# A change to a kernel

A Trainium2 kernel in raw Bass. Each change is traced through the code before it is run; then its result is given, and at the end why.

## The inputs

From the reference program:

~~~python
kernel_name = 'mk_hybrid_d1_jaxref_r8_e1bbb4'
~~~

The reference program's inputs, by name, type and shape:

~~~text
L0_attn_a_x: float32 [4, 512, 128]
L0_attn_a_Wq: float32 [128, 128]
L0_attn_a_bq: float32 [128]
L0_attn_a_Wk: float32 [128, 128]
L0_attn_a_bk: float32 [128]
L0_attn_a_Wv: float32 [128, 128]
L0_attn_a_bv: float32 [128]
L0_attn_a_Wo: float32 [128, 128]
L0_attn_a_bo: float32 [128]
L0_attn_b_Wqkv_w: float32 [3072, 128]
L0_attn_b_Wqkv_b: float32 [3072]
L0_attn_b_Wo_w: float32 [128, 1024]
L0_attn_b_Wo_b: float32 [128]
L0_attn_b_ghost: float32 [16]
L0_ffn_W_r: float32 [128, 128]
L0_ffn_W_k: float32 [128, 128]
L0_ffn_W_v: float32 [128, 128]
L0_ffn_mu_r: float32 [128]
L0_ffn_mu_k: float32 [128]
~~~

## The kernel

This version passes the check below. Parts that the changes do not touch are left out, as marked.

~~~python
from contextlib import ExitStack
import concourse.bass as bass
from concourse import mybir
F32 = mybir.dt.float32
F32R = mybir.dt.float32r
BF16 = mybir.dt.bfloat16
ALU = mybir.AluOpType
ACT = mybir.ActivationFunctionType
AX_X = mybir.AxisListType.X
P = 128
B = 4
S = 512
TILES = S // P
EPS = 1e-5
FLOAT_MAX = 3.0e38
HEADS = 16
HD_A = P // HEADS
GROUP = 4
GROUPS = HEADS // GROUP
BLK = GROUP * HD_A
SCALE_A = HD_A ** -0.5
STEPS = B * GROUPS
SEGS = 8
# ... lines 24 to 27 left out
HD_B = 64
PAIRS = HEADS // 2
SCALE_B = HD_B ** -0.5
CAUSAL = TILES * (TILES + 1) // 2 * P
ROW_AT = [P * i * (i + 1) // 2 for i in range(TILES + 1)]
SQ = 32
QUADS = P // SQ
SLOTS = 13
RUN = 2 * SLOTS * SQ
BLOCKS_IN = 16 * QUADS * QUADS
def nth(b, per, n):
    return max(b * per + n, 0)
LN_ORDER = [(0, b) for b in range(B)] + [(1, 0), (1, 1), (2, 0), (1, 2), (2, 1), (1, 3), (2, 2), (3, 0), (2, 3), (3, 1)] \
    + [(3, 2), (3, 3)]
LN_AT = {key: n for n, key in enumerate(LN_ORDER)}
class Chip:
# ... lines 44 to 47 left out
    def sems(self, *names):
        return [self.ctx.enter_context(self.nc.semaphore(n)) for n in names]
def memory(c):
    c.ps = c.ctx.enter_context(c.nc.psum_tensor("ps", [P, 8, 512], F32))
    c.x_res = c.sb("x_res", [P, B * TILES, P])
    c.ident = c.sb("ident", [P, P])
# ... lines 54 to 58 left out
    c.zero = c.sb("zero", [P, 1])
    c.minus_one = c.sb("minus_one", [P, 1])
    c.ln_carry = c.sb("ln_carry", [P, 1])
# ... lines 62 to 78 left out
    c.ghost = c.sb("ghost", [P, HEADS])
# ... lines 80 to 83 left out
    c.stats = c.sb("stats", [P, TILES, 6])
    c.mean_var = c.sb("mean_var", [P, TILES, 2])
# ... lines 86 to 99 left out
    c.a_tok = c.sb("a_tok", [P, TILES, P])
    c.a_chan = c.sb("a_chan", [P, S])
    c.xt = c.sb("xt", [P, S + 1])
    c.v_b = c.sb("v_b", [P, TILES, HEADS * HD_B])
    c.neg_max_b = c.sb("neg_max_b", [P, HEADS, TILES])
    c.sum_b = c.sb("sum_b", [P, HEADS, TILES])
    c.den_b = c.sb("den_b", [P, 2, TILES])
    c.inv_b = c.sb("inv_b", [P, 4, 2, TILES])
def semaphores(c):
    c.x0_loaded, c.ident_loaded, c.bias_loaded, c.bva_loaded = c.sems(
        "x0_loaded", "ident_loaded", "bias_loaded", "bva_loaded")
    c.ka_loaded, c.qa_loaded, c.va_loaded, c.x_loaded, c.boa_loaded, c.woa_loaded = c.sems(
        "ka_loaded", "qa_loaded", "va_loaded", "x_loaded", "boa_loaded", "woa_loaded")
    c.wb_loaded, c.later_loaded, c.out_stored = c.sems("wb_loaded", "later_loaded", "out_stored")
    c.ident_high, = c.sems("ident_high")
    c.w_hi, c.w_lo, c.set_const, c.wb_scaled, c.wb_high, c.wb_low = c.sems(
        "w_hi", "w_lo", "set_const", "wb_scaled", "wb_high", "wb_low")
    c.ln_stats, c.ln_mean, c.ln_eps, c.ln_rstd, c.ln_xn, c.ln_turned = c.sems(
        "ln_stats", "ln_mean", "ln_eps", "ln_rstd", "ln_xn", "ln_turned")
    c.xn_hi_ok, c.xn_lo_ok, c.x_bias = c.sems(
        "xn_hi_ok", "xn_lo_ok", "x_bias")
    c.n_ps, c.n_free, c.t_ps, c.t_free, c.oa_ps, c.oa_sb, c.oa_inv = c.sems(
        "n_ps", "n_free", "t_ps", "t_free", "oa_ps", "oa_sb", "oa_inv")
    c.ka_low, c.ka_ok, c.qa_low, c.qa_ok, c.m_hi, c.m_lo = c.sems(
        "ka_low", "ka_ok", "qa_low", "qa_ok", "m_hi", "m_lo")
    c.vb_ps, c.vb_ok, c.qb_ps, c.qb_hi, c.qb_lo, c.kb_ps = c.sems(
        "vb_ps", "vb_ok", "qb_ps", "qb_hi", "qb_lo", "kb_ps")
    c.kb_hi, c.kb_lo, c.s_ps, c.s_max, c.s_exp = c.sems(
        "kb_hi", "kb_lo", "s_ps", "s_max", "s_exp")
# ... lines 129 to 134 stand in the diff
    c.xt_ok, c.dx_ok, c.xr_ok, c.xk_ok, c.r_ps, c.k_ps = c.sems(
        "xt_ok", "dx_ok", "xr_ok", "xk_ok", "r_ps", "k_ps")
    c.r_tanh, c.k_relu, c.kact_ok, c.v_ps, c.gated_ok, c.f_added = c.sems(
        "r_tanh", "k_relu", "kact_ok", "v_ps", "gated_ok", "f_added")
def raw_weights(c):
# ... lines 140 to 143 left out
def first_loads_sync(c, sp, d):
    raw_ka, raw_qa, raw_va = raw_weights(c)
    sp.dma_start(c.x_res[:, 0:TILES, :], d["x"][0].rearrange("(t p) d -> p t d", p=P)).then_inc(c.x0_loaded, 16)
    sp.dma_start(raw_ka, d["wka"]).then_inc(c.ka_loaded, 16)
    sp.dma_start(raw_qa, d["wqa"]).then_inc(c.qa_loaded, 16)
    sp.dma_start(raw_va, d["wva"]).then_inc(c.va_loaded, 16)
    sp.dma_start(c.bva[:], d["bva"].partition_broadcast(P)).then_inc(c.bva_loaded, 16)
    sp.dma_start(c.boa[:], d["boa"].partition_broadcast(P)).then_inc(c.boa_loaded, 16)
    sp.dma_start(c.woa[:], d["woa"]).then_inc(c.woa_loaded, 16)
    for b in range(1, B):
        sp.dma_start(c.x_res[:, b * TILES:(b + 1) * TILES, :],
                     d["x"][b].rearrange("(t p) d -> p t d", p=P)).then_inc(c.x_loaded, 16)
def first_loads_scalar(c, act, d):
    act.dma_start(c.ident[:], d["ident"]).then_inc(c.ident_loaded, 16)
    for dst, src in ((c.bka[:], d["bka"]), (c.low_mask[:], d["low_mask"]), (c.bqa[:], d["bqa"])):
        act.dma_start(dst, src).then_inc(c.bias_loaded, 16)
def set_constants(c, pool):
    pool.memset(c.minus_half[:], -0.5).then_inc(c.set_const, 1)
    pool.memset(c.eps[:], EPS).then_inc(c.set_const, 1)
    pool.memset(c.zero[:], 0.0).then_inc(c.set_const, 1)
# ... lines 164 to 173 left out
def later_loads(c, sp, d):
    n = 0
    for dst, src in ((c.v_b[:].rearrange("p t n -> p (t n)")[:, 0:3 * HEADS * HD_B], d["wb"]),
                     (c.causal_mask[:, S - P:S], d["causal"]), (c.bqkb[:], d["bqkb"])):
        sp.dma_start(dst, src).then_inc(c.wb_loaded, 16)
    for dst, src in ((c.wr[:], d["wr"]), (c.wk[:], d["wk"]), (c.wv[:], d["wv"]), (c.mu[:], d["mu"]),
# ... lines 180 to 182 left out
        sp.dma_start(dst, src).then_inc(c.later_loaded, 16)
        n += 16
    sp.wait_ge(c.later_loaded, n)
def scale_later_weights(c, pool):
# ... lines 187 to 190 left out
    pool.tensor_scalar(raw[:, 0:n_q], raw[:, 0:n_q], SCALE_B, None, ALU.mult).then_inc(c.wb_scaled, 1)
    pool.tensor_scalar(c.bqkb[:, 0, :], c.bqkb[:, 0, :], SCALE_B, None, ALU.mult).then_inc(c.wb_scaled, 1)
    pool.memset(c.causal_mask[:, 0:S - P], 0.0).then_inc(c.wb_scaled, 1)
# ... lines 194 to 202 left out
def ln_statistics(c, dve, l, b):
    k = LN_AT[(l, b)]
    for t in range(TILES):
        dve.bn_stats(c.stats[:, t, :], c.x_res[:, bass.ds(b * TILES + t, 1), :]
                     .rearrange("p a d -> p (a d)")).then_inc(c.ln_stats, 1)
    dve.wait_ge(c.ln_eps, k)
    dve.wait_ge(c.ln_stats, nth(k, TILES, TILES))
    if k > 0:
        dve.wait_ge(c.ln_xn, TILES * k)
    dve.memset(c.ln_carry[:], 0.0)
    for t in range(TILES):
        dve.bn_aggr(c.mean_var[:, t, :], c.stats[:, t, :]).then_inc(c.ln_mean, 1)
def ln_normalise(c, dve, l, b):
# ... lines 216 to 218 left out
    for t in range(TILES):
        dve.tensor_scalar(c.xn[:, t, :], c.x_res[:, bass.ds(b * TILES + t, 1), :]
                          .rearrange("p a d -> p (a d)"), c.mean_var[:, t, 0:1], c.rstd[:, t:t + 1],
                          ALU.subtract, ALU.mult).then_inc(c.ln_xn, 1)
def ln_pool(c, pool, l, b):
    k = LN_AT[(l, b)]
    pool.wait_ge(c.ln_mean, nth(k, TILES, TILES))
    pool.tensor_tensor(c.var_eps[:], c.mean_var[:, :, 1], c.eps[:], ALU.add).then_inc(c.ln_eps, 1)
    pool.wait_ge(c.ln_eps, k + 1)
    pool.wait_ge(c.ln_xn, nth(k, TILES, 0))
    pool.tensor_tensor(c.rstd[:], c.var_eps[:], c.minus_half[:], ALU.pow).then_inc(c.ln_rstd, 1)
def ln_tensor(c, pe, l, b, bank):
    k = LN_AT[(l, b)]
    for t in range(TILES):
        pe.wait_ge(c.ln_xn, nth(k, TILES, t + 1))
        mm = pe.transpose(c.ps[:, bank, t * P:(t + 1) * P], c.xn[:, t, :], c.ident[:])
    mm.then_inc(c.ln_turned, 1)
# ... lines 236 to 240 left out
def add_bias(c, pool, l, b, bias):
    pool.wait_ge(c.ln_xn, TILES * (LN_AT[(l, b)] + 1))
    x_b = c.x_res[:, bass.ds(b * TILES, TILES), :]
    pool.tensor_tensor(x_b, x_b, bias[:].rearrange("p (a d) -> p a d", a=1).broadcast_to([P, TILES, P]),
                       ALU.add).then_inc(c.x_bias, 1)
class Mixing:
    def __init__(self, c, f, b):
        self.c, self.b, self.l, self.k = c, b, 2 * f + 1, f * B + b
        self.f, self.ln = f, LN_AT[(2 * f + 1, b)]
        if self.k < 2:
            flat, first = c.probs[:].rearrange("p s n -> p (s n)"), 10 * CAUSAL
        else:
            flat, first = c.v_a[:].rearrange("p b t h d -> p (b t h d)"), 0
        self.dx, self.xr, self.xk, self.gated, self.relu_k, self.k_act, self.tanh_r = \
            [flat[:, first + n * S:first + (n + 1) * S] for n in range(7)]
    def turn_input(self, pe, bank):
        pe.wait_ge(self.c.r_tanh, self.k)
        ln_tensor(self.c, pe, self.l, self.b, bank)
    def keys(self, pe, bank):
        c, k = self.c, self.k
        pe.wait_ge(c.gated_ok, k)
        pe.wait_ge(c.xk_ok, k + 1)
        pe.matmul(c.ps[:, bank, :], c.wk[:], self.xk, start=True, stop=True).then_inc(c.k_ps, 1)
    def receptance(self, pe, bank, shared=False):
        c, k = self.c, self.k
        pe.wait_ge(c.xt_ok, k + 1)
        pe.wait_ge(c.xr_ok, k + 1)
        if shared:
            pe.wait_ge(c.kact_ok, k + 1)
        for t in range(TILES):
            tok = slice(t * P, (t + 1) * P)
            mm = pe.matmul(c.ps[:, bank, tok], self.xr[:, tok], c.wr[:], start=True, stop=True)
        mm.then_inc(c.r_ps, 1)
    def values(self, pe, bank, shared=False):
        c, k = self.c, self.k
        pe.wait_ge(c.kact_ok, k + 1)
        if shared:
            pe.wait_ge(c.r_tanh, k + 1)
        for t in range(TILES):
            tok = slice(t * P, (t + 1) * P)
            mm = pe.matmul(c.ps[:, bank, tok], self.k_act[:, tok], c.wv[:], start=True, stop=True)
        mm.then_inc(c.v_ps, 1)
    def statistics(self, dve):
        if self.f == 0:
            dve.wait_ge(self.c.n_free, n_done("W", self.b))
        else:
            dve.wait_ge(self.c.b_added, self.b + 1)
        ln_statistics(self.c, dve, self.l, self.b)
    def normalise(self, engine):
        ln_normalise(self.c, engine, self.l, self.b)
    def reciprocal(self, pool):
        ln_pool(self.c, pool, self.l, self.b)
# ... lines 293 to 311 left out
    def squared(self, engine):
# ... lines 313 to 315 left out
        engine.tensor_tensor(self.k_act, self.relu_k, self.relu_k, ALU.mult).then_inc(c.kact_ok, 1)
    def rectify(self, act, bank):
        c, k = self.c, self.k
        act.wait_ge(c.k_ps, k + 1)
        act.wait_ge(c.kact_ok, k)
        act.activation(self.relu_k, c.ps[:, bank, :], ACT.Relu).then_inc(c.k_relu, 1)
# ... lines 322 to 326 left out
    def gate(self, dve, bank):
        c, k = self.c, self.k
        dve.wait_ge(c.r_tanh, k + 1)
        dve.wait_ge(c.v_ps, k + 1)
        dve.wait_ge(c.f_added, k)
        dve.scalar_tensor_tensor(out=self.gated, in0=self.tanh_r, scalar=1.0, in1=c.ps[:, bank, :],
                                 op0=ALU.add, op1=ALU.mult).then_inc(c.gated_ok, 1)
    def add(self, dve):
        c, k = self.c, self.k
        dve.wait_ge(c.gated_ok, k + 1)
        x_b = c.x_res[:, self.b * TILES:(self.b + 1) * TILES, :]
        dve.scalar_tensor_tensor(out=x_b, in0=self.gated.rearrange("p (t d) -> p t d", t=TILES),
                                 scalar=0.5, in1=x_b, op0=ALU.mult, op1=ALU.add).then_inc(c.f_added, 1)
    def keep_input(self, act, bank):
        c, k = self.c, self.k
        act.wait_ge(c.ln_turned, self.ln + 1)
        act.wait_ge(c.xr_ok, k)
        act.activation(c.xt[:, 1:S + 1], c.ps[:, bank, :], ACT.Copy).then_inc(c.xt_ok, 1)
    def receive(self, act, bank):
        c, k = self.c, self.k
        act.wait_ge(c.r_ps, k + 1)
        act.wait_ge(c.gated_ok, k)
        act.activation(self.tanh_r, c.ps[:, bank, :], ACT.Tanh, scale=0.5).then_inc(c.r_tanh, 1)
    def store(self, sp, out):
        sp.wait_ge(self.c.f_added, self.k + 1)
        sp.dma_start(out[self.b].rearrange("(t p) d -> p t d", p=P),
                     self.c.x_res[:, self.b * TILES:(self.b + 1) * TILES, :]).then_inc(self.c.out_stored, 16)
# ... lines 354 to 392 left out
def attention(c, d, out):
    nc, ps = c.nc, c.ps
    LAST = STEPS - 1
    ALL = B * PAIRS
    UNITS_OF_PAIR = 2 * TILES
    flat = c.probs[:].rearrange("p s n -> p (s n)")
    mix = [Mixing(c, f, b) for f in range(2) for b in range(B)]
# ... lines 400 to 415 left out
    def turned_of(s, i):
# ... lines 417 to 419 left out
        at = n % SEGS
# ... lines 421 to 423 left out
    def p_rows(i):
        return flat[:, 0:2 * CAUSAL].rearrange("p (a n) -> p a n", a=2)[:, :, ROW_AT[i]:ROW_AT[i + 1]]
    def squares(n):
        at = 2 * CAUSAL + (n % 2) * QUADS * RUN
        return flat[:, at:at + QUADS * RUN].rearrange("p (g r) -> p g r", g=QUADS)
    def turned(n):
        if n % 3 == 2:
            wide = c.q_stack[:].rearrange("p s n -> p (s n)").bitcast(F32)
            return wide[:, 0:QUADS * RUN].rearrange("p (g r) -> p g r", g=QUADS)
        at = 2 * CAUSAL + (2 + n % 3) * QUADS * RUN
        return flat[:, at:at + QUADS * RUN].rearrange("p (g r) -> p g r", g=QUADS)
    def blocks_in(n):
        return c.odd_in if n % 2 else c.even_in
    def out_at(n):
        return c.a_chan[:] if n % 2 else c.o_sb[:]
    inv_chan = c.pre[:, 1, :]
    def exchange(engine, n, g, parts=range(4)):
        engine.wait_ge(c.squares_ok, UNITS_OF_PAIR * (n + 1))
        wait(engine, c.ob_ps, n - 2)
        for h in parts:
            engine.dma_start(turned(n)[SQ * h:SQ * (h + 1), g, :], squares(n)[SQ * g:SQ * (g + 1), h, :])\
                  .then_inc(blocks_in(n), 16)
    VALUE_STEPS = (0, 1, 2, 4)
    OUT_STEP = 3
    def values_before(n):
        b, p = divmod(n, PAIRS)
        return 2 * TILES * b + 2 * sum(1 for v in VALUE_STEPS if v < p)
# ... lines 451 to 458 stand in the diff
        return v % TILES, v % (2 * TILES) // TILES
    def wait(engine, sem, count):
        if count > 0:
            engine.wait_ge(sem, count)
    with nc.Block() as block:
        @block.tensor
        def _(pe):
            def n_slot(*key):
                if key in N_LAST:
                    pe.wait_ge(c.n_free, N_AT[key])
                elif N_AT[key] >= 3:
                    pe.wait_ge(c.n_free, N_AT[key] - 2)
                return ps[:, n_bank(key), :]
            def t_slot(*key):
                if T_AT[key] >= 4:
# ... lines 474 to 476 left out
                    elif before[0] == "F":
                        pe.wait_ge(c.xt_ok, 1)
# ... lines 479 to 490 left out
            def project_values(b):
                out = n_slot("V", b)
                for t in range(TILES):
                    tok = slice(t * P, (t + 1) * P)
                    mm = three_passes(pe, out[:, tok], (c.xn_hi[:, tok], c.xn_lo[:, tok]), (c.wva_hi[:], c.wva_lo[:]))
                mm.then_inc(c.n_ps, 1)
            def turn_input(b):
                t_slot("LN", b)
                ln_tensor(c, pe, 0, b, t_bank(("LN", b)))
            def segment(s, i):
                turned = turned_of(s, i)
                for a in range(2):
# ... lines 503 to 510 left out
                    if turned is not None:
                        n, g, j, kt = turned
# ... lines 513 to 517 left out
            def turn_maxima(g):
# ... lines 519 to 521 left out
                for qt in range(TILES):
                    mm = pe.matmul(out[:, qt * P:(qt + 1) * P],
                                   c.max_cols[:, qt, :, :].rearrange("p j r -> p (j r)"), c.ident_r[:],
                                   start=False, stop=qt == TILES - 1)
                mm.then_inc(c.t_ps, 1)
            def times_values(g, kt):
# ... lines 528 to 532 left out
                pe.wait_ge(c.t_free, t_done("T", SEGS * g + 2 * kt + 1, 1))
                for j in range(GROUP):
                    mm = pe.matmul(ps[BLK * j:BLK * (j + 1), 7, :],
                                   c.v_a[:, b % 2, kt, GROUP * (g % GROUPS) + j, :], probs(j, kt),
                                   start=(kt == 0), stop=(kt == TILES - 1))
                mm.then_inc(c.oa_ps, 1)
            def turn_output(g):
                pe.wait_ge(c.oa_sb, g + 1)
                out = n_slot("O", g)
                for qt in range(TILES):
                    mm = pe.transpose(out[:, qt * P:(qt + 1) * P], c.o_sb[:, qt * P:(qt + 1) * P], c.ident[:])
                mm.then_inc(c.n_ps, 1)
            def turn_batch(b):
                pe.wait_ge(c.n_free, n_done("O", GROUPS * b + GROUPS - 1))
                out = ps[:, t_bank(("A", b)), :] if b == B - 1 else t_slot("A", b)
                for t in range(TILES):
                    mm = pe.transpose(out[:, t * P:(t + 1) * P], c.a_tok[:, t, :], c.ident[:])
                mm.then_inc(c.t_ps, 1)
            def output_product(b):
                pe.wait_ge(c.t_free, t_done("A", b))
                out = n_slot("W", b)
                for t in range(TILES):
                    mm = pe.matmul(out[:, t * P:(t + 1) * P], c.a_chan[:, t * P:(t + 1) * P], c.woa[:],
                                   start=True, stop=True)
                mm.then_inc(c.n_ps, 1)
# ... lines 558 to 594 left out
            def project_b(n, which, bank, done):
                col = which * HEADS * HD_B + (n % PAIRS) * P
                three_passes(pe, ps[:, bank, :], (c.wb_hi[:, col:col + P], c.wb_lo[:, col:col + P]),
                             (c.xn_hi[:], c.xn_lo[:])).then_inc(done, 1)
            def scores(n, i):
                w = (i + 1) * P
                q = slice(i * P, (i + 1) * P)
# ... lines 602 to 604 left out
                wait(pe, c.s_exp, UNITS_OF_PAIR * n + 2 * i - 2)
                for q_part, k_part in ((0, 2), (1, 2), (0, 3)):
                    for a in range(2):
                        rows = slice(HD_B * a, HD_B * (a + 1))
                        mm = pe.matmul(ps[:, 2 * (i % 2) + a, 0:w], part(n, q_part)[rows, q],
                                       part(n, k_part)[rows, 0:w],
                                       start=(q_part, k_part) == (0, 2), stop=(q_part, k_part) == (0, 3))
                mm.then_inc(c.s_ps, 1)
# ... lines 613 to 634 stand in the diff
                        h = (2 * n + a) % HEADS
                        first = (a * SLOTS + 4 * kt) * SQ
                        rows = slice(HD_B * a, HD_B * (a + 1))
                        out = ps[rows, 6, :].rearrange("p (g n) -> p g n", g=QUADS)[:, :, kt * SQ:P]
                        mm = pe.matmul(out, c.v_b[:, kt, h * HD_B:(h + 1) * HD_B],
                                       turned(n)[:, :, first:first + P - kt * SQ],
                                       start=(kt == 0), stop=(kt == TILES - 1))
                if kts[-1] == TILES - 1:
                    mm.then_inc(c.ob_ps, 1)
            def project_values_b(n, v):
                t, half = value_tile(v)
                tok = slice(t * P, (t + 1) * P)
                col = 2 * HEADS * HD_B + half * S
# ... lines 648 to 651 left out
                three_passes(pe, ps[:, value_bank(v), :], (c.xn_hi[:, tok], c.xn_lo[:, tok]),
                             (c.wb_hi[:, col:col + S], c.wb_lo[:, col:col + S])).then_inc(c.vb_ps, 1)
            def output_product_b(n):
                b, p = divmod(n, PAIRS)
                pe.wait_ge(c.o_normal, n + 1)
                if p == 0:
                    wait(pe, c.b_added, b)
                    pe.matmul(ps[:, 4, :], c.causal_mask[0:SQ, 0:P], c.causal_mask[0:SQ, :], start=True, stop=False)
                for t in range(TILES):
# ... lines 661 to 667 stand in the diff
                b, p = divmod(n, PAIRS)
                wait(pe, c.vb_ok, values_before(n))
                if p == PAIRS - 1:
                    pe.wait_ge(c.xn_lo_ok, B + b + 2)
                project_b(n + 1, 0, 7, c.qb_ps)
                m = mix[2 + (n - 1) // PAIRS]
                if p == 4:
                    pe.wait_ge(c.xt_ok, m.k + 1)
# ... lines 676 to 679 left out
                if p == 0 and n > 0:
                    pe.wait_ge(c.gated_ok, m.k + 1)
                project_b(n + 1, 1, 5, c.kb_ps)
            def last_steps():
# ... lines 684 to 725 left out
                pe.wait_ge(c.gated_ok, 2)
                pe.wait_ge(c.r_tanh, 2)
            def step_b(n):
# ... lines 729 to 746 left out
                else:
                    wait(pe, c.kb_lo, min(n + 2, ALL))
# ... lines 749 to 762 left out
                if n >= 4:
                    output_product_b(n - 4)
                if n >= 3:
                    turn_reciprocals(n - 3)
# ... lines 767 to 769 left out
            turn_input(0)
# ... lines 771 to 777 left out
            pe.wait_ge(c.woa_loaded, 16)
            pe.wait_ge(c.set_const, 8)
            pe.wait_ge(c.ident_high, 1)
            for s in range(STEPS):
                step(s)
# ... lines 783 to 806 stand in the diff
                j, qt = scores_of(s, i)
                if i == 0 and s >= 2:
                    dve.wait_ge(c.m_lo, s - 1)
                for a in range(2):
                    dve.wait_ge(c.n_ps, n_done("N", s, i, a))
                    dve.tensor_reduce(c.neg_max[:, s % 2, j + a, qt:qt + 1], ps[:, n_bank(("N", s, i, a)), :], AX_X,
                                      ALU.max, negate=True).then_inc(c.n_free, 1)
            def divide(g):
                at = BLK * (g % GROUPS)
                o = ps[:, n_bank(("O", g)), :].rearrange("p (t j d) -> p t j d", t=TILES, j=GROUP)
                dve.wait_ge(c.n_ps, n_done("O", g))
                dve.reciprocal(c.inv_a[:], o[:, :, :, HD_A]).then_inc(c.oa_inv, 1)
# ... lines 819 to 821 left out
                dve.tensor_tensor(c.a_tok[:, :, at:at + BLK].rearrange("p t (j d) -> p t j d", j=GROUP),
                                  o[:, :, :, 0:HD_A],
                                  c.inv_a[:].rearrange("p t (j a) -> p t j a", a=1)
                                  .broadcast_to([P, TILES, GROUP, HD_A]), ALU.mult).then_inc(c.n_free, 1)
            def keep_values(b):
# ... lines 827 to 829 left out
                dve.tensor_tensor(c.v_a[:, b % 2, :, :, 0:HD_A],
                                  ps[:, n_bank(("V", b)), :].rearrange("p (t h d) -> p t h d", t=TILES, h=HEADS),
                                  c.bva[:].rearrange("p (a h d) -> p a h d", a=1, h=HEADS)
                                  .broadcast_to([P, TILES, HEADS, HD_A]), ALU.add).then_inc(c.n_free, 1)
            def add_output(b):
                dve.wait_ge(c.n_ps, n_done("W", b))
                dve.wait_ge(c.x_bias, b + 1)
# ... lines 837 to 843 left out
            def stack_first_q():
                dve.wait_ge(c.t_free, t_done("Q", 0))
                dve.tensor_scalar(q_low(0), c.pre[:, 1, :], c.low_mask[:, 1:2], None, ALU.mult).then_inc(c.qa_low, 1)
# ... lines 847 to 867 left out
            def low(n, which, hi_ready, done, bank=7):
                dve.wait_ge(hi_ready, n + 1)
                dve.scalar_tensor_tensor(out=part(n, 2 * which + 1), in0=ps[:, bank, :],
                                         scalar=c.bqkb[:, which, n % PAIRS:n % PAIRS + 1],
                                         in1=part(n, 2 * which).bitcast(F32),
                                         op0=ALU.add, op1=ALU.subtract).then_inc(done, 1)
            def maxima_b(n, i):
                w = (i + 1) * P
                dve.wait_ge(c.s_ps, TILES * n + i + 1)
                if i == 0:
                    wait(dve, c.s_exp, UNITS_OF_PAIR * (n - PAIRS + 1))
                for a in range(2):
                    h = (2 * n + a) % HEADS
                    s = ps[:, 2 * (i % 2) + a, 0:w]
                    dve.tensor_tensor_reduce(out=s, in0=s, in1=c.causal_mask[:, S - w:S], scale=-1.0,
                                             scalar=FLOAT_MAX, op0=ALU.add, op1=ALU.min,
                                             accum_out=c.neg_max_b[:, h, i:i + 1]).then_inc(c.s_max, 1)
            def turn_squares(n, i):
                dve.wait_ge(c.s_exp, UNITS_OF_PAIR * n + 2 * i + 2)
                if i == 0:
                    wait(dve, blocks_in(n), BLOCKS_IN * (n // 2))
                for a in range(2):
# ... lines 890 to 904 stand in the diff
                dve.wait_ge(c.vb_ps, v + 1)
                wait(dve, c.ob_ps, PAIRS * b if half else PAIRS * b - PAIRS // 2)
                dve.tensor_tensor(c.v_b[:, kt, half * S:(half + 1) * S], ps[:, value_bank(v), :],
                                  c.bvb[:, half * S:(half + 1) * S], ALU.add).then_inc(c.vb_ok, 1)
            def add_output_b(b):
                dve.wait_ge(c.wob_ps, PAIRS * (b + 1))
                dve.wait_ge(c.x_bias, B + b + 1)
                x_b = c.x_res[:, b * TILES:(b + 1) * TILES, :]
                dve.tensor_tensor(x_b, ps[:, 4, :].rearrange("p (t d) -> p t d", t=TILES), x_b, ALU.add)\
                   .then_inc(c.b_added, 1)
            def input_low_b(b, bank=7):
                dve.wait_ge(c.xn_hi_ok, B + b + 1)
                dve.tensor_tensor(c.xn_lo[:], ps[:, bank, :], c.xn_hi[:].bitcast(F32), ALU.subtract)\
                   .then_inc(c.xn_lo_ok, 1)
            def last_steps():
# ... lines 920 to 936 left out
                mix[1].gate(dve, 1)
                mix[1].add(dve)
                low(0, 1, c.kb_hi, c.kb_lo, 2)
                mix[2].statistics(dve)
            def step_b(n):
                b, p = divmod(n, PAIRS)
                m = mix[2 + b]
                maxima_b(n, 0)
                if n == 0:
                    divide(LAST)
                if n >= 1:
                    turn_squares(n - 1, 3)
                maxima_b(n, 1)
# ... lines 950 to 960 stand in the diff
                if p == 7:
                    m.gate(dve, 5)
# ... lines 963 to 969 stand in the diff
                    if b + 1 < B:
                        dve.wait_ge(c.f_added, b + 2)
                        ln_statistics(c, dve, 2, b + 1)
                if p == 4:
# ... lines 974 to 980 stand in the diff
            dve.tensor_copy(c.ident_r[:], c.ident[:]).then_inc(c.ident_high, 1)
            dve.wait_ge(c.x0_loaded, 16)
            ln_statistics(c, dve, 0, 0)
            dve.wait_ge(c.ka_loaded, 16)
            split_weights(c, dve, c.wka_hi[:], c.wka_lo[:], raw_ka, 1)
# ... lines 986 to 993 left out
            dve.wait_ge(c.x_loaded, (B - 1) * 16)
            dve.wait_ge(c.bva_loaded, 16)
            dve.wait_ge(c.set_const, 8)
            for s in range(STEPS):
                step(s)
# ... lines 999 to 1015 stand in the diff
            def keep_k(n):
                act.wait_ge(c.t_ps, t_done("K", n))
                act.wait_ge(c.ka_ok, n)
                act.activation(c.pre[:, 0, :], ps[:, t_bank(("K", n)), :], ACT.Identity,
                               bias=c.bka[:, n % GROUPS:n % GROUPS + 1]).then_inc(c.t_free, 1)
# ... lines 1021 to 1025 left out
            def set_maxima(g):
                act.wait_ge(c.t_ps, t_done("M", g))
                act.activation(q_turned(g), ps[:, t_bank(("M", g)), :], ACT.Copy).then_inc(c.t_free, 1)
            def exponentials(s, i):
# ... lines 1030 to 1032 left out
                n, g, j, kt = turned
                if g >= 1:
                    act.wait_ge(c.oa_ps, TILES * (g - 1) + kt + 1)
# ... lines 1036 to 1039 left out
            def keep_output(g):
# ... lines 1041 to 1043 left out
                act.activation(c.o_sb[:], ps[:, 7, :], ACT.Copy).then_inc(c.oa_sb, 1)
            def keep_turned(b):
# ... lines 1046 to 1048 left out
                act.activation(c.a_chan[:], ps[:, t_bank(("A", b)), :], ACT.Copy).then_inc(c.t_free, 1)
            def input_high(b):
# ... lines 1051 to 1054 left out
                act.activation(c.xn_hi[:], ps[:, t_bank(("LN", b)), :], ACT.Copy).then_inc(c.xn_hi_ok, 1)
# ... lines 1056 to 1079 left out
            def high(n, which, ps_ready, done, bank=7):
                act.wait_ge(ps_ready, n + 1)
                wait(act, c.s_ps, TILES * (n - 1))
                act.activation(part(n, 2 * which), ps[:, bank, :], ACT.Identity,
                               bias=c.bqkb[:, which, n % PAIRS:n % PAIRS + 1]).then_inc(done, 1)
            def exponentials_b(n, i):
# ... lines 1086 to 1088 left out
                wait(act, c.squares_ok, UNITS_OF_PAIR * (n - 1) + 2 * (i + 1))
                if i == 0:
                    wait(act, c.den_ok, n - PAIRS + 1)
                for a in range(2):
                    h = (2 * n + a) % HEADS
                    act.wait_ge(c.s_max, UNITS_OF_PAIR * n + 2 * i + a + 1)
                    act.activation(p_rows(i)[:, a, :], ps[:, 2 * (i % 2) + a, 0:w], ACT.Exp,
                                   scale=-1.0, bias=c.neg_max_b[:, h, i:i + 1], accum_out=c.sum_b[:, h, i:i + 1])\
# ... lines 1097 to 1104 stand in the diff
                act.activation(out_at(n).rearrange("p (t g q) -> p t g q", t=TILES, g=QUADS),
                               ps[:, 6, :].rearrange("p (g t q) -> p t g q", g=QUADS, t=TILES), ACT.Copy)\
                   .then_inc(c.ob_sb, 1)
            def input_high_b(b, bank=7):
                act.wait_ge(c.ln_turned, LN_AT[(2, b)] + 1)
                if b == 0:
                    act.wait_ge(c.t_ps, t_done("Q", LAST))
                    act.wait_ge(c.n_ps, n_done("V", B - 1))
                else:
                    act.wait_ge(c.vb_ps, 2 * TILES * b)
                    act.wait_ge(c.kb_ps, PAIRS * b)
                act.activation(c.xn_hi[:], ps[:, bank, :], ACT.Copy).then_inc(c.xn_hi_ok, 1)
# ... lines 1117 to 1142 left out
            def step_b(n):
# ... lines 1144 to 1163 left out
                if p == 6:
                    if b + 1 < B:
                        input_high_b(b + 1)
                    m.receive(act, 5)
                if p == 7 and b == B - 1:
                    mix[6].keep_input(act, 7)
                if n >= 3:
                    keep_reciprocals(n - 3)
# ... lines 1172 to 1178 left out
            for n in range(2):
                keep_k(n)
                keep_q(n)
            for s in range(STEPS):
                step(s)
# ... lines 1184 to 1201 stand in the diff
        def _(sp):
# ... lines 1203 to 1210 stand in the diff
                mix[B + b].store(sp, out)
            sp.wait_ge(c.out_stored, B * 16)
        @block.gpsimd
        def _(pool):
            def split_maxima(g):
# ... lines 1216 to 1223 left out
            def masked(which, low):
                return (low, c.pre[:, which, :], c.low_mask[:, which:which + 1].broadcast_to([P, S]), ALU.mult)
# ... lines 1226 to 1266 left out
            def widen_reciprocals(n):
                heads = slice((2 * n) % HEADS, (2 * n) % HEADS + 2)
                pool.wait_ge(c.s_exp, UNITS_OF_PAIR * (n + 1))
                wait(pool, c.wide_ok, n)
                pool.tensor_tensor(c.den_b[:], c.sum_b[:, heads, :],
                                   c.ghost[:, heads].rearrange("p (a b) -> p a b", b=1)
                                   .broadcast_to([P, 2, TILES]), ALU.add).then_inc(c.den_ok, 1)
                pool.wait_ge(c.den_ok, n + 1)
                pool.tensor_tensor(c.inv_b[:, n % 4, :, :], c.den_b[:],
                                   c.minus_one[:].rearrange("p (a b) -> p a b", a=1).broadcast_to([P, 2, TILES]),
                                   ALU.pow).then_inc(c.inv_ok, 1)
                pool.wait_ge(c.inv_ok, n + 1)
                wait(pool, c.r_turned, n)
                pool.tensor_tensor(c.a_tok[:].rearrange("p t (a d) -> p t a d", a=2),
                                   c.inv_b[:, n % 4, :, :].rearrange("p a (t d) -> p t a d", d=1)
                                   .broadcast_to([P, TILES, 2, HD_B]),
                                   c.zero[:].rearrange("p (a b d) -> p a b d", a=1, b=1)
                                   .broadcast_to([P, TILES, 2, HD_B]), ALU.add).then_inc(c.wide_ok, 1)
            def divide_output(n):
                pool.wait_ge(c.ob_sb, n + 1)
                pool.wait_ge(c.r_sb, n + 1)
                pool.tensor_tensor(out_at(n), out_at(n), inv_chan, ALU.mult).then_inc(c.o_normal, 1)
# ... lines 1289 to 1303 left out
            for n in range(1, ALL):
                b, p = divmod(n, PAIRS)
                m = mix[2 + b]
                if n >= 4:
                    divide_output(n - 4)
                if n >= 3:
                    widen_reciprocals(n - 3)
                if n == 1:
                    m.reciprocal(pool)
                    m.normalise(pool)
# ... lines 1314 to 1317 left out
                        ln_normalise(c, pool, 2, b + 1)
                if p == 5 and b + 1 < B:
                    add_bias(c, pool, 2, b + 1, c.bob)
                if p == 6:
                    mix[3 + b].reciprocal(pool)
# ... lines 1323 to 1333 stand in the diff
        c = Chip(nc, ctx)
        memory(c)
        semaphores(c)
        attention(c, d, out)
def kernel(**inputs):
# ... lines 1339 to 1375 left out
~~~

## The check

Each version is built for the chip and then run in the instruction-level simulator with its race detector on. The run must end, and the outputs must be finite and agree with the reference within bounds. A version can fail by a data race, a semaphore race, a deadlock, NaN or inf, wrong values, a read of memory that it has not written, or a refusal by the build. The simulator fills memory that was never written with NaN and refuses most reads of bytes that still belong to an earlier tile.

## Change 1, to the kernel above

~~~diff
--- before.py
+++ after.py
@@ -129,6 +129,8 @@
     c.den_ok, c.inv_ok, c.r_turned, c.r_sb, c.o_normal = c.sems(
         "den_ok", "inv_ok", "r_turned", "r_sb", "o_normal")
     c.wide_ok, = c.sems("wide_ok")
+    c.end_turned, c.end_dve, c.end_act, c.end_den, c.end_inv, c.end_wide = c.sems(
+        "end_turned", "end_dve", "end_act", "end_den", "end_inv", "end_wide")
     c.squares_ok, c.even_in, c.odd_in = c.sems("squares_ok", "even_in", "odd_in")
     c.ob_ps, c.ob_sb, c.wob_ps, c.b_added = c.sems(
         "ob_ps", "ob_sb", "wob_ps", "b_added")
@@ -451,8 +453,23 @@
     def values_for(n):
         b, p = divmod(n, PAIRS)
         return 2 * TILES * b + (TILES if p < PAIRS // 2 else 2 * TILES)
+    END = ALL - 3
     def r_bank(n):
-        return 6 if n < ALL - 3 else 7
+        return 6 if n < END else (7, 5, 2)[n - END]
+    def last_turned(which):
+        at = 2 * CAUSAL + QUADS * RUN + S * which
+        return flat[:, at:at + S]
+    def last_block(a, k):
+        bank, at = {0: (a, 0), 1: (2 + a, 0), 2: (4, 2 * P * a), 3: (2 + a, 3 * P)}[k]
+        return last_turned(bank)[:, at:at + S - P * k]
+    def wide_at(n):
+        at = 2 * CAUSAL + 3 * QUADS * RUN + S * (n - END)
+        return flat[:, at:at + S]
+    def recip_at(n):
+        if n < END:
+            return inv_chan
+        at = 2 * CAUSAL + 3 * QUADS * RUN + S * (3 + n - END)
+        return flat[:, at:at + S] if n < ALL - 1 else last_turned(5)
     def value_bank(v):
         return 7 if v % 2 else 5
     def value_tile(v):
@@ -613,22 +630,29 @@
             def turn_reciprocals(n):
                 if r_bank(n) == 6:
                     pe.wait_ge(c.ob_sb, n + 1)
+                elif n == END:
+                    pe.wait_ge(c.xt_ok, mix[6].k + 1)
+                elif n == END + 1:
+                    pe.wait_ge(c.end_dve, 2)
                 else:
-                    wait(pe, c.r_sb, n)
-                    pe.wait_ge(c.xt_ok, mix[6].k + 1)
-                pe.wait_ge(c.wide_ok, n + 1)
+                    pe.wait_ge(c.end_act, 2)
+                if n < END:
+                    pe.wait_ge(c.wide_ok, n + 1)
+                else:
+                    pe.wait_ge(c.end_wide, n - END + 1)
                 for t in range(TILES):
-                    mm = pe.transpose(ps[:, r_bank(n), t * P:(t + 1) * P], c.a_tok[:, t, :], c.ident[:])
+                    wide = c.a_tok[:, t, :] if n < END else wide_at(n)[:, t * P:(t + 1) * P]
+                    mm = pe.transpose(ps[:, r_bank(n), t * P:(t + 1) * P], wide, c.ident[:])
                 mm.then_inc(c.r_turned, 1)
             def times_values_b(n, kts):
                 if kts[0] == 0:
                     pe.wait_ge(c.vb_ok, values_for(n))
                     if n == 0:
                         pe.wait_ge(c.n_free, n_done("W", B - 1))
-                    if n > 0 and r_bank(n - 1) == 6:
-                        pe.wait_ge(c.r_sb, n)
+                    if n > END:
+                        pe.wait_ge(c.o_normal, n)
                     else:
-                        wait(pe, c.ob_sb, n)
+                        wait(pe, c.r_sb, n)
                     pe.wait_ge(blocks_in(n), BLOCKS_IN * (n // 2 + 1))
                 for kt in kts:
                     for a in range(2):
@@ -661,7 +685,10 @@
                     tok = slice(t * P, (t + 1) * P)
                     mm = pe.matmul(ps[:, 4, tok], out_at(n)[:, tok], c.wob[:, p, :],
                                    start=False, stop=(p == PAIRS - 1 and t == TILES - 1))
-                mm.then_inc(c.wob_ps, 1)
+                    if n == ALL - 1:
+                        mm.then_inc(c.wob_ps, 1)
+                if n < ALL - 1:
+                    mm.then_inc(c.wob_ps, 1)
             def all_values(n):
                 times_values_b(n, range(TILES))
             def project_next(n):
@@ -783,24 +810,51 @@
             last_steps()
             for n in range(ALL):
                 step_b(n)
-            all_values(ALL - 3)
-            output_product_b(ALL - 4)
-            turn_reciprocals(ALL - 3)
+            def turn_last(i, k, a):
+                bank, at = {0: (a, i * P), 1: (2 + a, (i - 1) * P), 2: (5, 2 * P * a + (i - 2) * P), 3: (2 + a, 3 * P)}[k]
+                return pe.transpose(ps[:, bank, at:at + P], p_rows(i)[:, a, k * P:(k + 1) * P], c.ident[:])
+            def last_values():
+                n = ALL - 1
+                pe.wait_ge(c.end_dve, 3)
+                pe.wait_ge(c.end_act, 2)
+                for kt in range(TILES):
+                    for a in range(2):
+                        h = (2 * n + a) % HEADS
+                        mm = pe.matmul(ps[HD_B * a:HD_B * (a + 1), 0, kt * P:S], c.v_b[:, kt, h * HD_B:(h + 1) * HD_B],
+                                       last_block(a, kt), start=(kt == 0), stop=(kt == TILES - 1))
+                mm.then_inc(c.ob_ps, 1)
+            all_values(END)
             pe.wait_ge(c.s_exp, UNITS_OF_PAIR * ALL - 2)
-            mix[6].keys(pe, 1)
-            mix[6].receptance(pe, 0)
-            all_values(ALL - 2)
-            turn_reciprocals(ALL - 2)
-            output_product_b(ALL - 3)
-            mix[6].values(pe, 1)
-            output_product_b(ALL - 2)
+            pe.wait_ge(c.gated_ok, mix[5].k + 1)
+            for a in range(2):
+                for i in range(3):
+                    turn_last(i, 0, a)
+                turn_last(2, 2, a)
+            pe.wait_ge(c.s_exp, UNITS_OF_PAIR * ALL)
+            turn_last(3, 0, 0).then_inc(c.end_turned, 1)
+            turn_last(3, 0, 1).then_inc(c.end_turned, 1)
+            turn_last(3, 2, 0)
+            turn_last(3, 2, 1).then_inc(c.end_turned, 1)
+            for a in range(2):
+                for i in range(1, TILES):
+                    turn_last(i, 1, a)
+                turn_last(3, 3, a).then_inc(c.end_turned, 1)
+            turn_reciprocals(END)
+            output_product_b(END - 1)
+            all_values(END + 1)
+            turn_reciprocals(END + 1)
+            last_values()
             turn_reciprocals(ALL - 1)
-            all_values(ALL - 1)
+            output_product_b(END)
+            mix[6].keys(pe, 7)
+            output_product_b(END + 1)
+            mix[6].receptance(pe, 1)
             output_product_b(ALL - 1)
-            mix[7].turn_input(pe, 0)
-            mix[7].keys(pe, 1)
+            mix[6].values(pe, 3)
+            mix[7].turn_input(pe, 6)
+            mix[7].keys(pe, 5)
             mix[7].receptance(pe, 0)
-            mix[7].values(pe, 1)
+            mix[7].values(pe, 2)
         @block.vector
         def _(dve):
             def maxima(s, i):
@@ -890,15 +944,57 @@
                     to = squares(n).rearrange("p g (a s q) -> p a s g q", a=2, s=SLOTS)[:, a, bass.ds(i, i + 1, step=3), :, :]
                     dve.transpose(to, p_rows(i)[:, a, :].rearrange("p (k g q) -> p k g q", g=QUADS, q=SQ))\
                        .then_inc(c.squares_ok, 1)
-            def divide_last():
-                n = ALL - 1
+            def last_reciprocals(n):
+                heads = slice((2 * n) % HEADS, (2 * n) % HEADS + 2)
+                slot = c.inv_b[:, n % 4, :, :]
+                dve.wait_ge(c.s_exp, UNITS_OF_PAIR * (n + 1))
+                dve.wait_ge(c.wide_ok, n - 3)
+                dve.tensor_tensor(slot, c.sum_b[:, heads, :],
+                                  c.ghost[:, heads].rearrange("p (a b) -> p a b", b=1)
+                                  .broadcast_to([P, 2, TILES]), ALU.add).then_inc(c.end_den, 1)
+                dve.wait_ge(c.end_den, n - END + 1)
+                dve.reciprocal(slot, slot).then_inc(c.end_inv, 1)
+                dve.wait_ge(c.end_inv, n - END + 1)
+                dve.wait_ge(c.ob_ps, END)
+                dve.tensor_tensor(wide_at(n).rearrange("p (t a d) -> p t a d", t=TILES, a=2),
+                                  slot.rearrange("p a (t d) -> p t a d", d=1).broadcast_to([P, TILES, 2, HD_B]),
+                                  c.zero[:].rearrange("p (a b d) -> p a b d", a=1, b=1)
+                                  .broadcast_to([P, TILES, 2, HD_B]), ALU.add).then_inc(c.end_wide, 1)
+            def divide_last(n):
                 dve.wait_ge(c.ob_ps, n + 1)
                 dve.wait_ge(c.r_sb, n + 1)
                 dve.wait_ge(c.wob_ps, n - 1)
-                dve.tensor_tensor(out_at(n).rearrange("p (t g q) -> p t g q", t=TILES, g=QUADS),
-                                  ps[:, 6, :].rearrange("p (g t q) -> p t g q", g=QUADS, t=TILES),
-                                  inv_chan.rearrange("p (t g q) -> p t g q", t=TILES, g=QUADS), ALU.mult)\
-                   .then_inc(c.o_normal, 1)
+                if n == END:
+                    dve.wait_ge(c.o_normal, n)
+                if n < ALL - 1:
+                    dve.tensor_tensor(out_at(n).rearrange("p (t g q) -> p t g q", t=TILES, g=QUADS),
+                                      ps[:, 6, :].rearrange("p (g t q) -> p t g q", g=QUADS, t=TILES),
+                                      recip_at(n).rearrange("p (t g q) -> p t g q", t=TILES, g=QUADS), ALU.mult)\
+                       .then_inc(c.o_normal, 1)
+                else:
+                    dve.tensor_tensor(out_at(n), ps[:, 0, :], recip_at(n), ALU.mult).then_inc(c.o_normal, 1)
+            def keep_last(count, bank, which):
+                dve.wait_ge(c.end_turned, count)
+                dve.wait_ge(c.odd_in, BLOCKS_IN * (PAIRS * B // 2 - 1))
+                dve.tensor_copy(last_turned(which), ps[:, bank, :]).then_inc(c.end_dve, 1)
+            def last_output_and_statistics():
+                b = B - 1
+                k = LN_AT[(3, b)]
+                dve.wait_ge(c.x_bias, B + b + 1)
+                for t in range(TILES + 1):
+                    if t < TILES:
+                        x_t = c.x_res[:, b * TILES + t, :]
+                        dve.wait_ge(c.wob_ps, PAIRS * B + t)
+                        dve.tensor_tensor(x_t, ps[:, 4, t * P:(t + 1) * P], x_t, ALU.add).then_inc(c.b_added, 1)
+                    if t > 0:
+                        dve.wait_ge(c.b_added, b + t)
+                        dve.bn_stats(c.stats[:, t - 1, :], c.x_res[:, b * TILES + t - 1, :]).then_inc(c.ln_stats, 1)
+                dve.wait_ge(c.ln_eps, k)
+                dve.wait_ge(c.ln_stats, nth(k, TILES, TILES))
+                dve.wait_ge(c.ln_xn, TILES * k)
+                dve.memset(c.ln_carry[:], 0.0)
+                for t in range(TILES):
+                    dve.bn_aggr(c.mean_var[:, t, :], c.stats[:, t, :]).then_inc(c.ln_mean, 1)
             def keep_values_b(v):
                 kt, half = value_tile(v)
                 b = v // (2 * TILES)
@@ -950,11 +1046,13 @@
                 if n + 1 < ALL:
                     low(n + 1, 0, c.qb_hi, c.qb_lo)
                     low(n + 1, 1, c.kb_hi, c.kb_lo, 5)
-                turn_squares(n, 0)
+                if n < ALL - 1:
+                    turn_squares(n, 0)
                 if p == 4 and b > 0:
                     add_output_b(b - 1)
                 maxima_b(n, 2)
-                turn_squares(n, 1)
+                if n < ALL - 1:
+                    turn_squares(n, 1)
                 if p in VALUE_STEPS:
                     for v in (0, 1):
                         keep_values_b(values_before(n) + v)
@@ -963,7 +1061,8 @@
                 if p == 6 and b + 1 < B:
                     input_low_b(b + 1)
                 maxima_b(n, 3)
-                turn_squares(n, 2)
+                if n < ALL - 1:
+                    turn_squares(n, 2)
                 if n == 0:
                     add_output(B - 1)
                 if p == 3:
@@ -974,7 +1073,7 @@
                     m.mixed(dve)
                 if p == 5:
                     mix[3 + b].statistics(dve)
-                if p == 7:
+                if p == 7 and b + 1 < B:
                     m.add(dve)
             raw_ka, raw_qa, raw_va = raw_weights(c)
             dve.wait_ge(c.ident_loaded, 16)
@@ -999,17 +1098,24 @@
             last_steps()
             for n in range(ALL):
                 step_b(n)
-            turn_squares(ALL - 1, 3)
+            last_reciprocals(END)
+            last_reciprocals(END + 1)
+            keep_last(1, 0, 0)
+            keep_last(3, 5, 4)
+            keep_last(5, 3, 3)
+            divide_last(END)
+            last_reciprocals(ALL - 1)
+            mix[5].add(dve)
+            divide_last(END + 1)
             mix[6].mixed(dve)
-            mix[6].gate(dve, 1)
+            divide_last(ALL - 1)
+            last_output_and_statistics()
+            mix[6].gate(dve, 3)
+            mix[7].normalise(dve)
             mix[6].add(dve)
-            divide_last()
-            add_output_b(B - 1)
-            mix[7].statistics(dve)
-            mix[7].normalise(dve)
             mix[7].difference(dve)
             mix[7].mixed(dve)
-            mix[7].gate(dve, 1)
+            mix[7].gate(dve, 2)
             mix[7].add(dve)
         @block.scalar
         def _(act):
@@ -1097,8 +1203,13 @@
                        .then_inc(c.s_exp, 1)
             def keep_reciprocals(n):
                 act.wait_ge(c.r_turned, n + 1)
-                wait(act, c.o_normal, n)
-                act.activation(inv_chan, ps[:, r_bank(n), :], ACT.Copy).then_inc(c.r_sb, 1)
+                if n < END:
+                    wait(act, c.o_normal, n)
+                act.activation(recip_at(n), ps[:, r_bank(n), :], ACT.Copy).then_inc(c.r_sb, 1)
+            def keep_last(count, bank, which):
+                act.wait_ge(c.end_turned, count)
+                act.wait_ge(c.odd_in, BLOCKS_IN * (PAIRS * B // 2 - 1))
+                act.activation(last_turned(which), ps[:, bank, :], ACT.Copy).then_inc(c.end_act, 1)
             def keep_output_b(n):
                 act.wait_ge(c.ob_ps, n + 1)
                 wait(act, c.wob_ps, n - 1)
@@ -1184,18 +1295,15 @@
             last_steps()
             for n in range(ALL):
                 step_b(n)
-            keep_output_b(ALL - 3)
-            exchange(act, ALL - 1, 2)
-            exchange(act, ALL - 1, 3)
-            keep_reciprocals(ALL - 3)
-            mix[6].rectify(act, 1)
+            keep_last(2, 1, 1)
+            keep_last(4, 2, 2)
+            for n in range(END, ALL):
+                keep_reciprocals(n)
+            mix[6].rectify(act, 7)
             mix[6].square(act)
-            mix[6].receive(act, 0)
-            keep_output_b(ALL - 2)
-            keep_reciprocals(ALL - 2)
-            keep_reciprocals(ALL - 1)
-            mix[7].keep_input(act, 0)
-            mix[7].rectify(act, 1)
+            mix[6].receive(act, 1)
+            mix[7].keep_input(act, 6)
+            mix[7].rectify(act, 5)
             mix[7].square(act)
             mix[7].receive(act, 0)
         @block.sync
@@ -1203,8 +1311,9 @@
             first_loads_sync(c, sp, d)
             later_loads(c, sp, d)
             for n in range(ALL):
-                for g in range(QUADS - 1 if n + 1 < ALL else QUADS - 2):
-                    exchange(sp, n, g)
+                if n + 1 < ALL:
+                    for g in range(QUADS - 1):
+                        exchange(sp, n, g)
                 if n == 3 * PAIRS + 2:
                     mix[4].store(sp, out)
             for b in range(1, B):
@@ -1323,11 +1432,6 @@
                     mix[3 + b].normalise(pool)
             divide_output(ALL - 4)
             mix[6].difference(pool)
-            widen_reciprocals(ALL - 3)
-            divide_output(ALL - 3)
-            widen_reciprocals(ALL - 2)
-            widen_reciprocals(ALL - 1)
-            divide_output(ALL - 2)
             mix[7].reciprocal(pool)
 def build(nc, d, out):
     with ExitStack() as ctx:
~~~

### Trace

1. Hunks in order.
 - Six semaphores are added: `end_turned`, `end_dve`, `end_act`, `end_den`, `end_inv`, `end_wide`.
 - `END`=29. `r_bank` gives banks 7, 5, 2 for 29, 30, 31. `last_turned`, `last_block`, `wide_at`, `recip_at` are slices of `flat`.
 - PE: `turn_reciprocals` and `times_values_b` get new waits. `output_product_b(31)` increments `wob_ps` after each of its four matmuls.
 - PE tail: pair 31 is turned by `turn_last` into banks 0, 1, 2, 3, 5, and `last_values` writes bank 0. The mix 6 and 7 banks change.
 - DVE: `last_reciprocals`, `divide_last(n)`, `keep_last`, `last_output_and_statistics` are added. `turn_squares(31, ·)` is removed and `mix[5].add` moves.
 - ACT: `keep_last` is added; the tail `keep_output_b` and `exchange` of 31 go.
 - SP drops the exchange of 31. Pool drops the widening of 29 to 31 and the division of 29 and 30.

2. Space in `flat`. `CAUSAL`=1280 and `QUADS*RUN`=3328.
 - `p_rows` is 0..2560, even squares 2560..5888, odd squares 5888..9216.
 - `turned` with n%3==0 is 9216..12544; with n%3==1 it is 12544..15872.
 - `last_turned(0..5)` is 5888..8960, inside odd squares. Can it hit a DMA still reading squares(29)? Both `keep_last` functions wait `odd_in` >= 256*15 = 3840. Odd pairs 1..29 are 15 pairs, so all those reads have landed. Closed.
 - `wide_at` is 12544..14080 and `recip_at(29)`, `recip_at(30)` are 14080..15104, over turned(28). `dve.wait_ge(c.ob_ps, END)` means `times_values_b(28)` has read it. ACT's copies follow `r_turned`, which follows `end_wide`. turned(31) is never filled now. Closed.

3. Do removed squares starve a wait? `squares_ok` ends at 248. `exponentials_b(31, 3)` waits 8*30+8 = 248, and the exchange of 30 waits 248. Only the removed exchange of 31 wanted 256. `ob_sb` ends at 29; `divide_output(28)` and `turn_reciprocals(28)` want 29. `wide_ok` ends at 29; `last_reciprocals` wants 26, 27, 28. No starvation.

4. `turn_last` banks.
 - PE waits `s_exp` >= 254, so exponentials (31, 0..2) have finished with banks 0 and 1. Bank 5 was last read by `m.gate(dve, 5)` of mix 5, and `gated_ok` >= 6 covers it. Banks 2 and 3 are first written after `s_exp` >= 256.
 - Increments: 1 after bank 0 is full, 2 bank 1, 3 bank 5, 4 bank 2, 5 bank 3. DVE takes counts 1, 3, 5 from banks 0, 5, 3; ACT takes 2, 4 from banks 1, 2. No bank is written after its count until its reader has signalled.
 - Layout: k=0 has 512 columns in slices 0 and 1. k=1 has 384 at 0 of slices 2+a, k=3 has 128 at 384 there, and k=2 has 256 at 256a of slice 4. `last_block` reads the same places.

5. `last_values` waits `end_dve` 3 and `end_act` 2, covering all five copies. Its heads write partitions 0-63 and 64-127 of bank 0, so the starts clear different quadrants. Columns are in token order, and `divide_last(31)` uses `ps[:, 0, :]` without the g/t permutation. This agrees.

6. Reciprocals on DVE. In `last_reciprocals(29)` the add, the in-place reciprocal and the widening are separated by `end_den` and `end_inv` waits of 1, and in the calls for 30 and 31 by waits of 2, then 3. The slot n%4=1 was last read by `widen_reciprocals(25)`, giving `wide_ok` 26. Banks: 7 after `xt_ok` 7, 5 after `end_dve` 2, 2 after `end_act` 2. Closed.

7. `o_normal` has two producers, Pool up to 29 and DVE for 30, 31, 32. `divide_last(29)` waits `o_normal` >= 29 first, so the increments are ordered. `times_values_b(30)` waits 30, meaning bank 6 of pair 29 has been read.

8. Is there a cycle?
 - PE `turn_reciprocals(29)` needs `end_wide` 1, which DVE gives before its first `keep_last`. ACT then gives `r_sb` 30 and DVE divides 29.
 - `all_values(30)` follows, then `last_values`, with `turn_reciprocals(31)` needing `end_wide` 3 from after that division.
 - `output_product_b(29)` needs `o_normal` 30. `divide_last(31)` needs `wob_ps` 30, from `output_product_b(29)`.
 - `keys(6)` needs `xk_ok` 7 from `mix[6].mixed`, ahead of `divide_last(31)` on DVE. No cycle appears.

9. Tail banks: keys 6 in 7 (`o_normal` 30 implies `r_sb` 30); receptance 6 in 1; values 6 in 3; turn 7 in 6 (`o_normal` 31); keys 7 in 5; receptance 7 in 0 (`o_normal` 32); values 7 in 2 (`r_sb` 32). Each has a finished reader. `mix[5].add` still precedes `mix[6].gate`, which wants `f_added` 6.

10. The last output. For n=31 each t runs `mm = pe.matmul(ps[:, 4, tok], ...)` and then `mm.then_inc(c.wob_ps, 1)`. After pair 30 the value is 31, so the four increments give 32, 33, 34, 35. DVE waits `PAIRS * B + t` = 32..35 and reads `ps[:, 4, t * P:(t + 1) * P]`. Counts and bytes agree: tile 0 is complete at 32.
 Is bank 4 quiet while DVE reads tile 0? At 32 PE goes straight on to t=1, with columns 128..255 of bank 4 on all 128 partitions. It waits for nothing from DVE between the matmuls. DVE's read of columns 0..127 covers the same bank and the same four quadrants. The Trainium skill, on PSUM, states that a TensorE write and a VectorE read of one bank and quadrant at once is a collision even at disjoint columns, with no arbitration.
 One bank holds 512 fp32 columns, so all four tiles share bank 4. Nothing closes this. The group's `stop` also comes only at t=3, after DVE may read. The replaced `add_output_b(B - 1)` waited for the whole pair through `PAIRS * (b + 1)`, when one increment followed the last matmul.

11. Rest of that function: `b_added` goes 4..7, and `bn_stats` of tile t-1 waits 3+t, so each sum is written before it is read. `ln_stats` still grows by four. No other waiter breaks on `b_added` 7 or `wob_ps` 35.

12. Weighing. Regions, counts and queue order hold everywhere except bank 4. There PE writes tiles 1 to 3 with nothing ordering them against DVE's reads of tiles 0 to 2. The matmuls follow one another directly, so an overlap is likely. The forecast is a PSUM bank conflict on bank 4 between `output_product_b(31)` and `last_output_and_statistics`. The residual doubt is whether the detector judges by bank or only by bytes.

Verdict before the run: it fails with a data race (chance of passing: 40 in 100).

### Result

The version failed with a data race.

~~~text
PsumBankConflict: PSUM bank conflict (core 0): DVE READ(ps) and the earlier PE WRITE(ps) both use PSUM bank 4, partitions 0-31, and nothing orders them: the earlier instruction is PE instruction #2797 and engine DVE is only synchronized with PE instructions through #2796.
Prior Instruction I-4234 :  PE Matmult out=[dt.float32@ps_set+2176:[[4096, 128], [1, 128]]] in=[dt.float32@wob_set+896:[[1024, 128], [1, 128]], dt.float32@a_chan_set+128:[[512, 128], [1, 128]]] start_tensor_calc=False stop_tensor_calc=False tile_size=(128, 128) tile_position=(0, 0)  update:S[wob_ps]++1
Current Instruction I-6290 : DVE TensorTensor wait:S[wob_ps]>=32 out=[dt.float32@x_res_set+1536:[[2048, 128], [1, 128]]] in=[dt.float32@ps_set+2048:[[4096, 128], [1, 128]], dt.float32@x_res_set+1536:[[2048, 128], [1, 128]]] op=AluOpType.add  update:S[b_added]++1
~~~

## Trying a fix

Step 10 found it: the DVE add waits only `wob_ps` >= 32, through PE #2796, while PE #2797 (tile 1, offset 2176) writes bank 4. DVE must wait for 35, the last increment; its shared accumulation bank rules out splitting tiles elsewhere.

~~~diff
--- before.py
+++ after.py
@@ -985,5 +985,5 @@
                     if t < TILES:
                         x_t = c.x_res[:, b * TILES + t, :]
-                        dve.wait_ge(c.wob_ps, PAIRS * B + t)
+                        dve.wait_ge(c.wob_ps, PAIRS * B + TILES - 1)
                         dve.tensor_tensor(x_t, ps[:, 4, t * P:(t + 1) * P], x_t, ALU.add).then_inc(c.b_added, 1)
                     if t > 0:
~~~

Count 35 comes with the fourth matmul of `output_product_b(31)`, after which PE writes bank 4 no more, so every DVE read there is ordered. No cycle arises: that product needs `o_normal` 32, given by `divide_last(31)` earlier on DVE, and `mix[6].mixed` also precedes the wait. The per-tile sums and statistics stay. What remains is a later fault in the reordered mix 6 and 7 tail, partly resting on left-out lines; the printed bank hand-overs there look closed. Chance of passing: 83 in 100.

The patched version passed the check.

The run confirms that the order is sufficient in the simulator; the patched version was not run on a chip. The patch cures the fault and gives up only the overlap of the adds and of the first statistics with the later matmuls; counts 32 to 34 now release nothing. "DVE must wait for 35" is too strong: one increment after the last matmul, as before the change, with a wait for 32 would also do. The shared bank does not by itself rule out other banks: the tiles of pair 31 could form groups of their own in banks whose readers have finished, with a further add; that was not tried.

## Why change 1 failed

The rule, from the message and the Trainium skill's page on PSUM, is that two engines must be ordered by bank and quadrant, even at disjoint columns. Before the change a single increment after the pair's last matmul protected these lines.

A run on a chip would go wrong if the accesses overlap: the skill page gives `PSUM_COLLISION`, with colliding readers mostly getting wrong data. The chip was not run.

The trace in hindsight. The forecast was right, and by the right cause; step 10 decided it. The result settles step 12's doubt: the detector judges by bank and partitions, not only by bytes. Step 1 is wrong in one detail on which nothing turned: for `n < END`, `recip_at` returns `inv_chan`, a slice of `c.pre` and not of `flat`.

Steps 3, 8 and 9 rest partly on left-out lines (the calls of `keep_output_b` in ACT's `step_b`, the body of `mixed`). The patched version keeps the new tail, with its per-tile adds and statistics, and passed, so in the simulator it bears out their finding of no starved wait, no cycle and no unordered bank in that tail.

To carry over. When a change splits one completion count into per-tile counts so that a reader can start early, check whether the tiles still to be written by TensorE share the reader's PSUM bank and any of its quadrants; disjoint columns do not separate them.
